# A change to a kernel

A Trainium2 kernel in raw Bass. Each change is traced through the code before it is run; then its result is given, and at the end why.

## The inputs

The reference program's inputs, by name, type and shape:

~~~text
x: float32 [2, 2048, 512]
cond_1024: float32 [2, 512]
itok_BxS_2_50255: int32 [2, 2048]
L0_cond_W: float32 [512, 1024]
L0_cond_b: float32 [512]
L0_cond_alpha: float32 [512]
L1_cond_time_maa_k: float32 [512]
L1_cond_time_maa_r: float32 [512]
L1_cond_w_recept: float32 [512, 512]
L1_cond_w_key: float32 [16, 512, 1024]
L1_cond_w_value: float32 [16, 1024, 512]
L2_cond_W_z: float32 [512, 512]
L2_cond_U_z: float32 [512, 512]
L2_cond_C_z: float32 [512, 512]
L2_cond_b_z: float32 [512]
L2_cond_W_r: float32 [512, 512]
L2_cond_U_r: float32 [512, 512]
L2_cond_C_r: float32 [512, 512]
L2_cond_b_r: float32 [512]
L2_cond_W: float32 [512, 512]
L2_cond_U: float32 [512, 512]
L2_cond_C: float32 [512, 512]
L2_cond_b: float32 [512]
L3_cond_base_layer: float32 [512, 512]
L3_cond_w1: float32 [512, 512]
L3_cond_b1: float32 [512]
L3_cond_w2: float32 [512, 8192]
L3_cond_b2: float32 [8192]
L3_cond_ln_g: float32 [512]
L3_cond_ln_b: float32 [512]
~~~

## The kernel

This version passes the check below. Parts that the changes do not touch are left out, as marked.

~~~python
import concourse.bass as bass
from concourse import mybir
from contextlib import ExitStack
F32 = mybir.dt.float32
BF16 = mybir.dt.bfloat16
I32 = mybir.dt.int32
ALU = mybir.AluOpType
ACT = mybir.ActivationFunctionType
AX_X = mybir.AxisListType.X
P = 128
B = 2
T = 2048
D = 512
NG = 4
KC = D // P
S = KC * B
TC = 256
NCH = T // TC
TOKC = TC * B
# ... lines 20 to 34 stand in the diff
LN_EPS = 1e-5
NPIECE = 2 * D * RANK // D
HASH = 5099 % E
def clear_semaphores(nc, sems):
    with nc.Block() as block:
        @block.vector
        def _(dve):
            for sem in sems:
                dve.sem_clear(sem)
def steps8(t, n):
    return t[:, n * S:(n + 1) * S]
def grouped(t):
    return t.rearrange("p (c b) -> p c b", b=B)
def turned(t):
    return t[:, 0:P].rearrange("p (c r) -> p c r", c=KC)[:, :, 0:B]
def wait_alone(k, engine, sem, value):
    engine.wait_ge(sem, value)
    engine.sem_inc(k.passed, 1)
def matvec(pe, bank, w, h):
    for k in range(KC):
        for j in range(NG):
            last = pe.matmul(bank[32 * j:32 * j + B, 0:P], h[:, k, :], w[:, k, j * P:(j + 1) * P],
# ... lines 57 to 64 left out
def conditioning(nc, k, dram):
    with ExitStack() as ctx:
        sb = lambda n, s, d=F32: ctx.enter_context(nc.sbuf_tensor(n, s, d))
        sem = lambda n: ctx.enter_context(nc.semaphore(n))
# ... lines 69 to 76 left out
        ones = sb("ones", [P, P])
        cen = sb("centred", [P, S])
        sq = sb("squares", [P, S])
# ... lines 80 to 82 left out
        hid = sb("hidden", [P, S])
        loads, loads2, low_loaded = sem("c_loads"), sem("c_base"), sem("c_low")
        w2_in = [sem("c_w2_even"), sem("c_w2_odd")]
        xw_ps, xw_ready = sem("c_xw_ps"), sem("c_xw_ready")
        xw_out = [sem("c_xw_out_even"), sem("c_xw_out_odd")]
        v, pes, acts, lowps, lowuse = sem("c_dve"), sem("c_pe"), sem("c_act"), sem("c_lowps"), sem("c_lowuse")
# ... lines 89 to 91 left out
        def _(sp):
# ... lines 93 to 98 left out
            with sp.Fori(0, NPIECE // 2) as i:
                for s in range(2):
                    sp.wait_ge(xw_ready, 2 * i + s + 1)
                    sp.dma_start(w2[:, s], dram["w2"][:, bass.ds(2 * i + s, 1)].rearrange("p o k n -> p (o k) n")).then_inc(w2_in[s], 16)
# ... lines 103 to 113 left out
        def _(dve):
            n = [0]
            def step(ins):
                n[0] += 1
                ins.then_inc(v, 1)
                dve.wait_ge(v, n[0])
# ... lines 120 to 145 left out
            with dve.Fori(0, NPIECE // 2) as i:
                for s in range(2):
                    dve.wait_ge(xw_ps, 2 * i + s + 3)
                    dve.wait_ge(xw_out[s], 16 * i + 16)
                    dve.tensor_tensor(xw[:, s], bank[6 + s][0:B, :], b2[:, s], ALU.add).then_inc(xw_ready, 1)
            dve.wait_ge(loads2, 16)
            for b in range(B):
                for c in range(KC):
                    dve.wait_ge(lowps, b * KC + c + 1)
                    dve.tensor_tensor(k.layer[:, b, c, :], base[:, c, :], bank[(b * KC + c) % 2][:, :], ALU.add).then_inc(lowuse, 1)
            dve.wait_ge(lowuse, B * KC)
        @block.scalar
        def _(act):
# ... lines 159 to 161 left out
            act.activation(hid[:], hp[:], ACT.Gelu).then_inc(acts, 1)
            act.sem_inc(xw_out[0], 16)
            act.sem_inc(xw_out[1], 16)
            with act.Fori(0, NPIECE // 2) as i:
                for s in range(2):
                    act.wait_ge(xw_ready, 2 * i + s + 3)
                    act.dma_start(dram["xw"][:, bass.ds(2 * i + s, 1), :].rearrange("b o n -> b (o n)"), xw[:, s]).then_inc(xw_out[s], 16)
        @block.tensor
        def _(pe):
            def over_features(out, lhs, rhs):
                for c in range(KC):
                    last = pe.matmul(out, lhs(c), rhs(c), start=(c == 0), stop=(c == KC - 1))
                return last
            pe.sem_inc(xw_ps, 2)
# ... lines 176 to 178 left out
            over_features(bank[0][:, 0:2], lambda c: ones[:], lambda c: cond[:, c, :]).then_inc(pes, 1)
            pe.wait_ge(v, 6)
            over_features(bank[1][:, 0:2], lambda c: ones[:], lambda c: grouped(sq[:])[:, c, :]).then_inc(pes, 1)
            for g in range(3):
                for o in range(KC):
                    last = over_features(bank[2 + g][:, o * B:(o + 1) * B], lambda c: cw[:, g, c, o, :], lambda c: cond[:, c, :])
                last.then_inc(pes, 1)
            pe.wait_ge(v, 14)
            for o in range(KC):
                last = over_features(bank[5][:, o * B:(o + 1) * B], lambda c: w1[:, c, o, :], lambda c: grouped(ae[:])[:, c, :])
            last.then_inc(pes, 1)
            pe.wait_ge(acts, 2)
            with pe.Fori(0, NPIECE // 2) as i:
                for s in range(2):
                    pe.wait_ge(w2_in[s], 32 * i + 32)
                    pe.wait_ge(xw_ready, 2 * i + s + 1)
                    over_features(bank[6 + s][0:B, :], lambda c: grouped(hid[:])[:, c, :], lambda c: w2[:, s, c, :]).then_inc(xw_ps, 1)
# ... lines 196 to 202 left out
def routing(nc, k, dram):
    with ExitStack() as ctx:
        sb = lambda n, s, d=F32: ctx.enter_context(nc.sbuf_tensor(n, s, d))
        sem = lambda n: ctx.enter_context(nc.semaphore(n))
        tok = sb("tok", [P, NT], I32)
        ei = sb("expert_i", [P, NT], I32)
        ef = sb("expert", [P, NT])
        iota_e = sb("iota_e", [P, E], I32)
        iota_n = sb("iota_n", [P, NT], I32)
        iota_ef = sb("iota_ef", [P, E])
        trash = sb("trash", [P, NT])
        hot = sb("one_hot", [P, NT, E])
        tot = sb("totals", [P, NT, E])
        run = [sb("run_a", [P, NT, E]), sb("run_b", [P, NT, E])]
        pos = sb("pos", [P, NT])
# ... lines 218 to 236 stand in the diff
            pool.iota(iota_n[:], pattern=[[P, NT]], base=E * CAP, channel_multiplier=1).then_inc(made, 1)
            pool.memset(upto[:], 1.0).then_inc(made, 1)
            pool.memset(k.ident[:], 0.0).then_inc(made, 1)
            pool.memset(ones[:], 1.0).then_inc(made, 1)
            pool.memset(zeros[:], 0.0).then_inc(made, 1)
            pool.wait_ge(made, 6)
            pool.affine_select(out=upto[:], in_=upto[:], pattern=[[1, P]], compare_op=ALU.is_ge, fill=0.0, base=0, channel_multiplier=-1).then_inc(made, 1)
            pool.affine_select(out=k.ident[:], in_=k.ident[:], pattern=[[-1, P]], compare_op=ALU.not_equal, fill=1.0, base=0, channel_multiplier=1).then_inc(made, 1)
        @block.vector
        def _(dve):
            n = [0]
            def step(ins):
                n[0] += 1
                ins.then_inc(v, 1)
                dve.wait_ge(v, n[0])
            dve.wait_ge(tok_in, 16)
            dve.wait_ge(made, 6)
            step(dve.tensor_scalar(ei[:], tok[:], E - 1, None, ALU.bitwise_and))
            step(dve.tensor_scalar(ei[:], ei[:], HASH, None, ALU.mult))
            step(dve.tensor_scalar(ei[:], ei[:], E - 1, None, ALU.bitwise_and))
            step(dve.tensor_copy(ef[:], ei[:]))
            step(dve.tensor_copy(iota_ef[:], iota_e[:]))
            step(dve.tensor_copy(trash[:], iota_n[:]))
            step(dve.tensor_tensor(hot[:], ef[:].unsqueeze(2).to_broadcast([P, NT, E]), iota_ef[:].unsqueeze(1).to_broadcast([P, NT, E]), ALU.is_equal))
            dve.wait_ge(counted, 1)
            step(dve.tensor_copy(tot[:].rearrange("p n e -> p (n e)"), k.banks[1][:, :]))
            step(dve.tensor_copy(run[0][:], tot[:]))
            a = 0
            d = 1
            while d < NT:
                step(dve.tensor_copy(run[1 - a][:, 0:d], run[a][:, 0:d]))
# ... lines 268 to 280 stand in the diff
            step(dve.tensor_copy(k.put[:], dif[:]))
            step(dve.tensor_scalar(slot[:], slot[:], -float(E * CAP), None, ALU.add))
# ... lines 283 to 288 stand in the diff
            pe.wait_ge(v, 7)
# ... lines 290 to 295 stand in the diff
    tag = k.next_run()
    with ExitStack() as ctx:
        sb = lambda n, s, d=F32: ctx.enter_context(nc.sbuf_tensor(n + tag, s, d))
        sems = []
        def sem(n):
            sems.append(ctx.enter_context(nc.semaphore(n + tag)))
            return sems[-1]
        loads, ready = sem("s_loads"), sem("s_ready")
        if with_l:
            wh = sb("l_wh", [P, KC, D])
            wz = sb("l_wz", [P, KC, KC, P])
            vecs = sb("l_b_alpha", [P, 2, KC])
            leak = sb("leak", [P, S])
# ... lines 309 to 311 left out
            warm = sb("warm", [P, D], BF16)
            tl = sb("l_t", [P, P])
            pl, gl, gx, hl, up = (sb(n, [P, S]) for n in ("l_pre", "l_gate", "l_gate_x", "l_h_leak", "l_update"))
            l_proj, l_projected, l_staged, l_ps, l_pre, l_gate, l_chain, l_h, l_added = (sem("l_" + n) for n in (
                "proj", "projected", "staged", "ps", "pre", "gate", "chain", "h", "added"))
            bl = k.banks[7]
        if with_g:
# ... lines 319 to 323 left out
            pz, pr, ph, gz, gr, gh, rh, zh, keep = (sb(n, [P, S]) for n in (
                "pre_z", "pre_r", "pre_h", "gate_z", "gate_r", "cand", "rh", "z_cand", "keep_h"))
            g_proj, g_projected, g_staged, g_added = (sem("g_" + n) for n in ("proj", "projected", "staged", "added"))
            r_ps, z_ps, h_ps, pre_r, pre_z, pre_h, r_gate, z_gate, cand, rh_ready, g_chain, g_h = (sem("g_" + n) for n in (
# ... lines 328 to 342 left out
        def _(pe):
            pe.wait_ge(loads, n_loads)
            pe.wait_ge(ready, 1)
            with pe.Fori(0, CM) as c:
                if with_l:
                    for o in range(KC):
                        if with_g:
                            pe.wait_ge(g_projected, c * (3 * KC) + KC)
                        for q in range(KC):
                            last = pe.matmul(k.banks[o][:, :], wz[:, q, o, :], chunk_steps(k.A, leaky * CM + c)[:, :, q, :],
                                             start=(q == 0), stop=(q == KC - 1))
                        last.then_inc(l_proj, 1)
                if with_g:
                    for g in range(3):
                        for o in range(KC):
# ... lines 358 to 360 left out
                            for q in range(KC):
                                last = pe.matmul(k.banks[o][:, :], wg[:, g, q, o, :], chunk_steps(k.A, gru * CM + c)[:, :, q, :],
# ... lines 363 to 381 left out
        def _(act):
# ... lines 383 to 386 left out
            with act.Fori(0, CM) as c:
# ... lines 388 to 394 left out
                if with_g:
                    act.wait_ge(g_added, c * (2 * NBLK) + 2)
                    for g in range(3):
                        for o in range(KC):
                            act.wait_ge(g_proj, c * (3 * KC) + g * KC + o + 1)
                            for b in range(B):
                                last = act.activation(xg[:, g].rearrange("p (t c b) -> p t c b", c=KC, b=B)[:, :, o, b],
# ... lines 402 to 424 left out
        def _(pool):
# ... lines 426 to 443 left out
            with pool.Fori(0, CM) as c:
# ... lines 445 to 454 left out
                with pool.Fori(0, NBLK - 1) as i:
                    for half, a, b in halves():
# ... lines 457 to 461 left out
                        if with_g:
                            pool.tensor_copy(g_ring[:, :, a:b], xg[:, :, bass.ds(ahead, HB * S)]).then_inc(g_staged, 1)
# ... lines 464 to 466 left out
        def _(dve):
            if with_l:
# ... lines 469 to 473 left out
                dve.sem_inc(l_h, 1)
            if with_g:
                for t in (bz, br, bh):
                    dve.memset(t[:, 0:P], 0.0)
                dve.sem_inc(g_h, 1)
# ... lines 479 to 485 left out
            def pre_activation(bank, t, x, out, ps, st, chain, links, done):
# ... lines 487 to 489 left out
                dve.tensor_tensor(grouped(out[:]), turned(t), grouped(x), ALU.add).then_inc(done, 1)
            with dve.Fori(0, CM) as c:
                with dve.Fori(0, NBLK) as i:
                    for u in range(U):
                        st = c * TC + i * U + u
                        if with_l:
# ... lines 496 to 498 left out
                            dve.tensor_tensor(hl[:], steps8(k.h_leaky, (u - 1) % U), leak[:], ALU.mult).then_inc(l_chain, 1)
# ... lines 500 to 505 left out
                        if with_l:
                            dve.wait_ge(l_gate, st + 1)
                            dve.tensor_tensor(gx[:], gl[:], steps8(x_ring, u), ALU.mult).then_inc(l_chain, 1)
                            dve.wait_ge(l_chain, 4 * st + 3)
                            dve.tensor_tensor(up[:], gx[:], hl[:], ALU.add).then_inc(l_chain, 1)
                        if with_g:
                            dve.wait_ge(r_gate, st + 1)
                            dve.tensor_tensor(rh[:], gr[:], h, ALU.mult).then_inc(rh_ready, 1)
                            pre_activation(bz, tz, steps8(g_ring[:, Z], u), pz, z_ps, st, g_chain, 5 * st + 2, pre_z)
                            dve.wait_ge(z_gate, st + 1)
                            dve.scalar_tensor_tensor(keep[:], gz[:], -1.0, h, ALU.add, ALU.mult).then_inc(g_chain, 1)
                            pre_activation(bh, th, steps8(g_ring[:, H], u), ph, h_ps, st, g_chain, 5 * st + 4, pre_h)
                            dve.wait_ge(cand, st + 1)
                            dve.tensor_tensor(zh[:], gz[:], gh[:], ALU.mult).then_inc(g_chain, 1)
                            dve.wait_ge(g_chain, 5 * st + 5)
                            if u % HB == 0:
                                dve.wait_ge(g_added, (c * NBLK + i) * 2 + u // HB + 1)
                            dve.tensor_tensor(steps8(k.h_gru, u), zh[:], keep[:], ALU.subtract).then_inc(g_h, 1)
    clear_semaphores(nc, sems)
def experts(nc, k, dram, m):
    tag = k.next_run()
    with ExitStack() as ctx:
        sb = lambda n, s, d=F32: ctx.enter_context(nc.sbuf_tensor(n + tag, s, d))
        sems = []
        def sem(n):
# ... lines 531 to 541 stand in the diff
            rows = c1.enter_context(nc.sbuf_tensor("rows" + tag, [P, TPC, D], F32))
            put = [c1.enter_context(nc.sbuf_tensor(f"put{n}" + tag, [P, 1], I32)) for n in range(TPC)]
            block = c1.enter_context(nc.Block())
            @block.sync
            def _(sp):
                sp.dma_start(maa[:], dram["maa"]).then_inc(maa_in, 16)
                for s in range(2):
                    sp.dma_start(key[s][:], dram["w_key"][s]).then_inc(w_in[s], 16)
                    sp.dma_start(val[s][:], dram["w_value"][s]).then_inc(w_in[s], 16)
            @block.vector
            def _(dve):
                dve.wait_ge(maa_in, 16)
                dve.sem_inc(mixed, 1)
                with dve.Fori(0, CM) as c:
                    now = chunk_steps(k.A, m * CM + c)
                    dve.tensor_copy(k.before[:, bass.ds((m * CM + c + 1) * S, S)], k.A[:, bass.ds((m * CM + c + 1) * (TC * S), S)]).then_inc(shifted, 1)
                    minus_previous(dve, dx, k, now, m * CM + c).then_inc(shifted, 1)
                    dve.wait_ge(shifted, 2 * c + 2)
                    dve.wait_ge(rows_t, c * TPC + TPC)
                    for o in range(KC):
                        last = dve.scalar_tensor_tensor(xk[:, o].rearrange("p b t -> p t b"), dx[:, :, o, :], maa[:, 0, o:o + 1],
                                                 now[:, :, o, :], ALU.mult, ALU.add)
                    last.then_inc(mixed, 1)
                    dve.wait_ge(mixed, c + 2)
                    wait_alone(k, dve, rows_free, c + 1)
                    for n in range(TPC):
                        last = dve.tensor_copy(put[n][:], k.put[:, bass.ds((m * CM + c) * TH + (n // TH) * (NT // B) + n % TH, 1)])
                    last.then_inc(idx_ready, 1)
            @block.tensor
            def _(pe):
                pe.sem_inc(rows_t, TPC)
                with pe.Fori(0, CM) as c:
                    pe.wait_ge(mixed, c + 2)
                    for n in range(TPC):
                        pe.wait_ge(rows_ready, c * TPC + n + 1)
                        for o in range(KC):
                            last = pe.transpose(k.banks[n][:, o * P:(o + 1) * P], xk[:, o, n // TH, (n % TH) * P:(n % TH + 1) * P], k.ident[:])
                        last.then_inc(rows_t, 1)
            @block.scalar
            def _(act):
                act.sem_inc(rows_ready, TPC)
                with act.Fori(0, CM) as c:
                    act.wait_ge(rows_free, c + 1)
                    for n in range(TPC):
                        act.wait_ge(rows_t, c * TPC + n + 1 + TPC)
                        act.activation(rows[:, n, :], k.banks[n][:, :], ACT.Copy).then_inc(rows_ready, 1)
            @block.gpsimd
            def _(pool):
                pool.sem_inc(rows_free, 1)
                with pool.Fori(0, CM) as c:
                    pool.wait_ge(idx_ready, c + 1)
# ... lines 593 to 679 stand in the diff
    with ExitStack() as ctx:
        sb = lambda n, s, d=F32: ctx.enter_context(nc.sbuf_tensor(n + tag, s, d))
        sems = []
        def sem(n):
            sems.append(ctx.enter_context(nc.semaphore(n + tag)))
            return sems[-1]
        maa = sb("maa_again", [P, 2, KC])
        wr = sb("w_recept", [P, KC, KC, P])
        dx = sb("dxr", [P, TC, KC, B])
        xr = sb("xr", [P, KC, TOKC])
        r = sb("recept", [P, KC, TC, B])
        get = [sb(f"get{n}", [P, 1], I32) for n in range(TPC)]
        y = sb("y_rows", [P, TPC, D])
# ... lines 693 to 699 stand in the diff
            sp.dma_start(maa[:], dram["maa"]).then_inc(loads, 16)
            sp.dma_start(wr[:], dram["w_recept"]).then_inc(loads, 16)
        @block.vector
        def _(dve):
            dve.wait_ge(loads, 32)
            dve.sem_inc(mulled, TPC)
            with dve.Fori(0, CM) as i:
                now = chunk_steps(k.A, m * CM + i)
                wait_alone(k, dve, yt_ps, i * TPC + TPC)
                for n in range(TPC):
                    last = dve.tensor_copy(get[n][:], k.get[:, bass.ds((m * CM + i) * TH + (n // TH) * (NT // B) + n % TH, 1)])
                last.then_inc(idx_ready, 1)
                minus_previous(dve, dx, k, now, m * CM + i).then_inc(shifted, 1)
                dve.wait_ge(shifted, i + 1)
                dve.wait_ge(r_ps, i * KC + KC)
                for o in range(KC):
                    last = dve.scalar_tensor_tensor(xr[:, o].rearrange("p (t b) -> p t b", b=B), dx[:, :, o, :], maa[:, 1, o:o + 1],
                                                    now[:, :, o, :], ALU.mult, ALU.add)
                last.then_inc(mixed, 1)
                dve.wait_ge(r_ready, i * KC + 2 * KC)
                for n in range(TPC):
                    b, h = n // TH, n % TH
                    dve.wait_ge(yt_ps, i * TPC + n + 1 + TPC)
                    dve.tensor_tensor(ry[:, n], r[:, :, h * P:(h + 1) * P, b], k.banks[4 + n][:, :].rearrange("p (c t) -> p c t", c=KC), ALU.mult).then_inc(mulled, 1)
                    dve.wait_ge(mulled, i * TPC + n + 1 + TPC)
                    here = k.A[:, bass.ds(S + (m * CM + i) * (TC * S) + h * (P * S), P * S)].rearrange("p (t c b) -> p c t b", c=KC, b=B)[:, :, :, b]
                    dve.tensor_tensor(here, here, ry[:, n], ALU.add).then_inc(added, 1)
                dve.wait_ge(added, (i + 1) * TPC)
        @block.tensor
        def _(pe):
            pe.wait_ge(loads, 32)
            pe.sem_inc(yt_ps, TPC)
            pe.sem_inc(r_ps, KC)
            with pe.Fori(0, CM) as i:
                pe.wait_ge(mixed, i + 1)
                pe.wait_ge(r_ready, i * KC + KC)
                for o in range(KC):
                    for q in range(KC):
# ... lines 738 to 744 stand in the diff
                    last.then_inc(yt_ps, 1)
        @block.scalar
        def _(act):
            act.sem_inc(r_ready, KC)
            with act.Fori(0, CM) as i:
                act.wait_ge(mulled, i * TPC + TPC)
                for o in range(KC):
                    act.wait_ge(r_ps, i * KC + o + 1 + KC)
                    act.activation(r[:, o].rearrange("p t b -> p (t b)"), k.banks[o][:, :], ACT.Sigmoid).then_inc(r_ready, 1)
        @block.gpsimd
        def _(pool):
            with pool.Fori(0, CM) as i:
                pool.wait_ge(idx_ready, i + 1)
# ... lines 758 to 764 stand in the diff
        sem = lambda n: ctx.enter_context(nc.semaphore(n))
        o_sb = [ctx.enter_context(nc.sbuf_tensor(f"out_sb{s}", [P, TC * S], F32)) for s in range(2)]
        out_ps, out_ready = sem("o_ps"), sem("o_ready")
        stored = [sem("o_stored0"), sem("o_stored1")]
        block = ctx.enter_context(nc.Block())
        @block.tensor
        def _(pe):
            with pe.Fori(0, NCH) as c:
                for o in range(KC):
                    pe.wait_ge(out_ready, c * KC + o + 1)
                    for b in range(B):
                        for q in range(KC):
                            last = pe.matmul(k.banks[o][:, b * TC:(b + 1) * TC], k.layer[:, b, q, o * P:(o + 1) * P],
                                             chunk_steps(k.A, c)[:, :, q, b], start=(q == 0 and b == 0), stop=(q == KC - 1),
                                             skip_group_check=True)
                    last.then_inc(out_ps, 1)
        @block.vector
        def _(dve):
            dve.sem_inc(out_ready, KC)
            dve.sem_inc(stored[0], 16)
            dve.sem_inc(stored[1], 16)
            with dve.Fori(0, NCH // 2) as i:
                for s in range(2):
                    c = 2 * i + s
                    dve.wait_ge(stored[s], 16 * i + 16)
                    for o in range(KC):
                        dve.wait_ge(out_ps, c * KC + o + 1)
                        dve.scalar_tensor_tensor(o_sb[s][:].rearrange("p (t c b) -> p b t c", c=KC, b=B)[:, :, :, o],
                                                 chunk_steps(k.A, c)[:, :, o, :].rearrange("p t b -> p b t"), 2.0,
                                                 k.banks[o][:, :].rearrange("p (b t) -> p b t", b=B), ALU.mult, ALU.add).then_inc(out_ready, 1)
        @block.sync
        def _(sp):
            with sp.Fori(0, NCH // 2) as i:
                for s in range(2):
                    c = 2 * i + s
                    sp.wait_ge(out_ready, c * KC + 2 * KC)
                    sp.dma_start(out[:, bass.ds(c * (TC * S), TC * S)], o_sb[s][:]).then_inc(stored[s], 16)
# ... lines 802 to 808 left out
def cond_resid_program(nc, dram, out):
    dram["xw"] = nc.dram_tensor("adapter_rows", (B, NPIECE, D), F32, kind="Internal").ap()
    dram["expert_in"] = nc.dram_tensor("expert_in", (E * CAP + NTOK, D), F32, kind="Internal").ap()
    dram["expert_out"] = nc.dram_tensor("expert_out", (E * CAP + 1, D), F32, kind="Internal").ap()
    with ExitStack() as ctx:
        k = Kept()
        keep = lambda n, s, d=F32: ctx.enter_context(nc.sbuf_tensor(n, s, d))
        k.A = keep("acts", [P, (T + 1) * S])
        k.layer = keep("layer", [P, B, KC, D])
        k.vg = keep("gru_const", [P, 3, S])
        k.bgru = keep("gru_bias", [P, 3, KC])
        k.ident = keep("ident", [P, P])
        k.h_leaky = keep("h_leaky", [P, U * S])
        k.h_gru = keep("h_gru", [P, U * S])
# ... lines 823 to 845 stand in the diff
    import numpy as np
    import concourse.bacc as bacc
    from concourse.bass_utils import run_bass_kernel_spmd
    def features_first(a, *axes):
        a = np.ascontiguousarray(a)
        for ax in sorted((x % a.ndim for x in axes), reverse=True):
            s = a.shape
            a = a.reshape(s[:ax] + (4, 4, 32) + s[ax + 1:])
            a = np.moveaxis(a, ax + 1, ax)
            a = a.reshape(s[:ax] + (4, 128) + s[ax + 1:])
        return a
    def moving(w):
        return np.ascontiguousarray(features_first(w, 0).transpose(1, 0, 2))
    def stationary(w):
        return np.ascontiguousarray(features_first(w, 0, 1).transpose(1, 0, 2, 3))
    def vector(v):
        return features_first(v, 0).T
# ... lines 863 to 869 stand in the diff
    b2 = a["L3_cond_b2"].reshape(2, 4, 4, 32, RANK).transpose(0, 4, 2, 1, 3).reshape(1, NPIECE * D)
    arrays = {
        "x": x.reshape(P, T * S),
        "cond": features_first(a["cond_1024"], 1).transpose(2, 1, 0).reshape(P, S),
        "tok": a["itok_BxS_2_50255"].reshape(NT, P).T,
        "wh": moving(w0[:, :D].T),
        "wz": stationary(w0[:, D:].T),
        "l0v": np.stack([vector(a["L0_cond_b"]), vector(a["L0_cond_alpha"])], 1),
        "maa": np.stack([vector(a["L1_cond_time_maa_k"]), vector(a["L1_cond_time_maa_r"])], 1),
        "w_recept": stationary(a["L1_cond_w_recept"].T),
        "w_key": wk,
        "w_value": wv,
        "ug": np.stack([moving(a["L2_cond_" + n]) for n in ("U_z", "U_r", "U")]),
# ... lines 883 to 885 left out
        "base": stationary(a["L3_cond_base_layer"]).reshape(P, KC, D),
        "w1": stationary(a["L3_cond_w1"]),
        "w2": w2,
        "b2": np.broadcast_to(b2, (B, NPIECE * D)),
# ... lines 890 to 893 left out
    dram = {n[3:]: nc.dram_tensor(n, v.shape, mybir.dt.from_np(v.dtype), kind="ExternalInput").ap() for n, v in arrays.items()}
# ... lines 895 to 898 left out
~~~

## The check

Each version is built for the chip and then run in the instruction-level simulator with its race detector on. The run must end, and the outputs must be finite and agree with the reference within bounds. A version can fail by a data race, a semaphore race, a deadlock, NaN or inf, wrong values, a read of memory that it has not written, or a refusal by the build. The simulator fills memory that was never written with NaN and refuses most reads of bytes that still belong to an earlier tile.

## Change 1, to the kernel above

~~~diff
--- before.py
+++ after.py
@@ -20,15 +20,17 @@
 U = 32
 HB = U // 2
 NBLK = TC // U
-NM = 2
+NM = 4
 CM = NCH // NM
 E = 16
 F = 1024
 FC = F // P
 CAP = B * T // E
-SC = CAP // P
+PASSES = CAP // P
+FH = F // 512
 NTOK = B * T
 NT = NTOK // P
+Q = NT // B // NM
 TPC = TOKC // P
 TH = TC // P
 RANK = 8
@@ -218,19 +220,24 @@
         keep = sb("keep", [P, NT])
         slot = sb("slot", [P, NT])
         dif = sb("dif", [P, NT])
+        rank = sb("rank", [P, NT])
+        late = sb("late", [P, NT])
+        pairs = sb("pairs_f", [1, 2 * NM])
         upto = sb("upto", [P, P])
         ones = sb("r_ones", [P, P])
         zeros = sb("r_zeros", [P, D])
-        tok_in, made, v, counted, zero_out = sem("r_tok"), sem("r_made"), sem("r_dve"), sem("r_counted"), sem("r_zero_out")
+        tok_in, made, v, counted, late_made, late_counted, zero_out = (sem("r_" + n) for n in (
+            "tok", "made", "dve", "counted", "late_made", "late_counted", "zero_out"))
         block = ctx.enter_context(nc.Block())
         @block.sync
         def _(sp):
             sp.dma_start(tok[:], dram["tok"]).then_inc(tok_in, 16)
             sp.wait_ge(made, 6)
-            for n in range(E * SC):
+            for n in range(E * PASSES):
                 sp.dma_start(dram["expert_in"][n * P:(n + 1) * P, :], zeros[:]).then_inc(zero_out, 16)
+                sp.dma_start(dram["expert_out"][n * P:(n + 1) * P, :], zeros[:]).then_inc(zero_out, 16)
             sp.dma_start(dram["expert_out"][E * CAP:E * CAP + 1, :], zeros[0:1, :]).then_inc(zero_out, 16)
-            sp.wait_ge(zero_out, 16 * (E * SC + 1))
+            sp.wait_ge(zero_out, 16 * (2 * E * PASSES + 1))
         @block.gpsimd
         def _(pool):
             pool.iota(iota_e[:], pattern=[[1, E]], base=0, channel_multiplier=0).then_inc(made, 1)
@@ -268,13 +275,35 @@
                 step(dve.tensor_tensor(run[1 - a][:, d:NT], run[a][:, d:NT], run[a][:, 0:NT - d], ALU.add))
                 a = 1 - a
                 d *= 2
-            step(dve.tensor_tensor(tot[:], run[a][:], tot[:], ALU.subtract))
-            step(dve.tensor_tensor(tot[:], tot[:], k.banks[0][:, :].rearrange("p (n e) -> p n e", e=E), ALU.add))
-            step(dve.tensor_tensor(tot[:], tot[:], hot[:], ALU.mult))
-            step(dve.tensor_reduce(pos[:], tot[:], AX_X, ALU.add))
+            within = k.banks[0][:, :].rearrange("p (n e) -> p n e", e=E)
+            def place(out, before):
+                step(dve.tensor_tensor(before[:], before[:], within, ALU.add))
+                step(dve.tensor_tensor(before[:], before[:], hot[:], ALU.mult))
+                step(dve.tensor_reduce(out[:], before[:], AX_X, ALU.add))
+            step(dve.tensor_tensor(run[a][:], run[a][:], tot[:], ALU.subtract))
+            place(pos, run[a])
             step(dve.tensor_scalar(keep[:], pos[:], float(CAP), None, ALU.is_le))
-            step(dve.tensor_scalar(slot[:], ef[:], float(CAP), -1.0, ALU.mult, ALU.add))
-            step(dve.tensor_tensor(slot[:], slot[:], pos[:], ALU.add))
+            tiles = lambda t: t[:].rearrange("p (g q) e -> p g q e", q=Q)
+            a = 0
+            d = 1
+            step(dve.tensor_copy(run[0][:], tot[:]))
+            while d < Q:
+                step(dve.tensor_copy(tiles(run[1 - a])[:, :, 0:d], tiles(run[a])[:, :, 0:d]))
+                step(dve.tensor_tensor(tiles(run[1 - a])[:, :, d:Q], tiles(run[a])[:, :, d:Q], tiles(run[a])[:, :, 0:Q - d], ALU.add))
+                a = 1 - a
+                d *= 2
+            for q in range(Q):
+                step(dve.tensor_tensor(tiles(run[1 - a])[:, NM:2 * NM, q], tiles(run[a])[:, NM:2 * NM, q], tiles(run[a])[:, 0:NM, Q - 1], ALU.add))
+            step(dve.tensor_copy(run[1 - a][:, 0:NT // B], run[a][:, 0:NT // B]))
+            a = 1 - a
+            step(dve.tensor_tensor(run[a][:], run[a][:], tot[:], ALU.subtract))
+            place(rank, run[a])
+            step(dve.tensor_scalar(late[:], rank[:], float(P), None, ALU.is_gt))
+            step(dve.tensor_scalar(slot[:], ef[:], float(P), -1.0, ALU.mult, ALU.add))
+            step(dve.tensor_tensor(slot[:], slot[:], rank[:], ALU.add))
+            step(dve.tensor_scalar(dif[:], late[:], float((E - 1) * P), None, ALU.mult))
+            step(dve.tensor_tensor(slot[:], slot[:], dif[:], ALU.add))
+            dve.tensor_tensor(late[:], late[:], keep[:], ALU.mult).then_inc(late_made, 1)
             step(dve.tensor_tensor(dif[:], slot[:], trash[:], ALU.subtract))
             step(dve.tensor_tensor(dif[:], dif[:], keep[:], ALU.mult))
             step(dve.tensor_tensor(dif[:], dif[:], trash[:], ALU.add))
@@ -283,6 +312,13 @@
             step(dve.tensor_tensor(slot[:], slot[:], keep[:], ALU.mult))
             step(dve.tensor_scalar(slot[:], slot[:], float(E * CAP), None, ALU.add))
             step(dve.tensor_copy(k.get[:], slot[:]))
+            dve.wait_ge(late_counted, 1)
+            step(dve.tensor_reduce(pairs[:].rearrange("p (b m) -> p b m", b=B),
+                                   k.banks[2][0:1, 0:NT].rearrange("p (b m q) -> p b m q", b=B, m=NM), AX_X, ALU.add))
+            step(dve.tensor_tensor(pairs[:, 0:NM], pairs[:, 0:NM], pairs[:, NM:2 * NM], ALU.add))
+            step(dve.tensor_scalar(pairs[:, 0:NM], pairs[:, 0:NM], 1.0, None, ALU.min))
+            step(dve.tensor_scalar(pairs[:, 0:NM], pairs[:, 0:NM], float(E // 2), float(E // 2), ALU.mult, ALU.add))
+            step(dve.tensor_copy(k.pairs[:], pairs[:, 0:NM]))
         @block.tensor
         def _(pe):
             pe.wait_ge(made, 8)
@@ -290,6 +326,8 @@
             flat = hot[:].rearrange("p n e -> p (n e)")
             pe.matmul(k.banks[0][:, :], upto[:], flat, start=True, stop=True)
             pe.matmul(k.banks[1][:, :], ones[:], flat, start=True, stop=True).then_inc(counted, 1)
+            pe.wait_ge(late_made, 1)
+            pe.matmul(k.banks[2][:, 0:NT], ones[:], late[:], start=True, stop=True).then_inc(late_counted, 1)
 def recurrences(nc, k, dram, leaky, gru):
     Z, R, H = range(3)
     with_l, with_g = leaky is not None, gru is not None
@@ -531,11 +569,11 @@
             sems.append(ctx.enter_context(nc.semaphore(n + tag)))
             return sems[-1]
         maa = sb("maa", [P, 2, KC])
-        key = [sb(f"w_key{s}", [P, KC, FC, P]) for s in range(2)]
+        key = [sb(f"w_key{s}", [P, KC, F]) for s in range(2)]
         val = [sb(f"w_value{s}", [P, FC, D]) for s in range(2)]
         w_in = [sem(f"m_w_in{s}") for s in range(2)]
-        maa_in, shifted, mixed, rows_t, rows_ready, idx_ready, scattered, rows_free = (sem("m_" + n) for n in (
-            "maa_in", "shifted", "mixed", "rows_t", "rows_ready", "idx_ready", "scattered", "rows_free"))
+        maa_in, shifted, mixed, rows_t, rows_ready, idx_ready, rows_free = (sem("m_" + n) for n in (
+            "maa_in", "shifted", "mixed", "rows_t", "rows_ready", "idx_ready", "rows_free"))
         with ExitStack() as c1:
             dx = c1.enter_context(nc.sbuf_tensor("dx" + tag, [P, TC, KC, B], F32))
             xk = c1.enter_context(nc.sbuf_tensor("xk" + tag, [P, KC, B, TC], F32))
@@ -593,87 +631,103 @@
                     for n in range(TPC):
                         wait_alone(k, pool, rows_ready, c * TPC + n + 1 + TPC)
                         pool.indirect_dma_start(out=dram["expert_in"][:, :], out_offset=bass.IndirectOffsetOnAxis(ap=put[n][:, 0:1], axis=0),
-                                                in_=rows[:, n, :], in_offset=None).then_inc(scattered, 16)
-                    pool.wait_ge(scattered, 16 * TPC * (c + 1))
+                                                in_=rows[:, n, :], in_offset=None).then_inc(k.scattered, 16)
+                    wait_alone(k, pool, k.scattered, 16 * TPC * (m * CM + c + 1))
                     pool.sem_inc(rows_free, 1)
         with ExitStack() as c2:
-            xin = [c2.enter_context(nc.sbuf_tensor(f"xin{s}" + tag, [P, SC, D], F32)) for s in range(2)]
-            xt = c2.enter_context(nc.sbuf_tensor("xt" + tag, [P, KC, CAP], F32))
-            rel = [c2.enter_context(nc.sbuf_tensor(f"relu{s}" + tag, [P, CAP], F32)) for s in range(2)]
-            hid = c2.enter_context(nc.sbuf_tensor("hid" + tag, [P, FC, CAP], F32))
-            yo = c2.enter_context(nc.sbuf_tensor("yo" + tag, [P, SC, D], F32))
+            sb2 = lambda n, s: c2.enter_context(nc.sbuf_tensor(n + tag, s, F32))
+            xin = [sb2(f"xin{s}", [P, D]) for s in range(2)]
+            xt = sb2("xt", [P, KC, P])
+            rel = [sb2(f"relu{h}", [P, 512]) for h in range(FH)]
+            sq = [sb2(f"hidden_rows{h}", [P, 512]) for h in range(FH)]
+            hid = sb2("hidden", [P, FC, P])
+            yo = [sb2(f"yo{s}", [P, D]) for s in range(2)]
             x_in = [sem(f"m_x_in{s}") for s in range(2)]
-            turned_ps, xt_ready, key_ps, rel_ready, hid_ready, val_ps, yo_ready, y_out = (
+            y_out = [sem(f"m_y_out{s}") for s in range(2)]
+            x_ps, xt_ready, key_ps, rel_ready, sq_ready, hid_ps, hid_ready, val_ps, yo_ready = (
                 sem("m_" + n) for n in (
-                    "turned_ps", "xt_ready", "key_ps", "rel_ready", "hid_ready", "val_ps", "yo_ready", "y_out"))
+                    "x_ps", "xt_ready", "key_ps", "rel_ready", "sq_ready", "hid_ps", "hid_ready", "val_ps", "yo_ready"))
             block = c2.enter_context(nc.Block())
+            def pairs_of(engine):
+                return engine.value_load(k.pairs[0:1, bass.ds(m, 1)], min_val=E // 2, max_val=PASSES * E // 2)
+            def slots(name, item):
+                return dram[name][bass.ds(item * P, P), :]
             @block.sync
             def _(sp):
+                pairs = pairs_of(sp)
                 for s in range(2):
-                    sp.dma_start(xin[s][:], dram["expert_in"][s * CAP:(s + 1) * CAP, :].rearrange("(s p) d -> p s d", p=P)).then_inc(x_in[s], 16)
-                with sp.Fori(0, E // 2 - 1) as i:
+                    sp.dma_start(xin[s][:], slots("expert_in", s)).then_inc(x_in[s], 16)
+                with sp.Fori(0, pairs - 1) as i:
                     for s in range(2):
-                        sp.wait_ge(val_ps, (2 * i + s + 2) * SC)
-                        nxt = 2 * i + s + 2
-                        sp.dma_start(key[s][:], dram["w_key"][bass.ds(nxt, 1)].rearrange("e p a b c -> (e p) a b c")).then_inc(w_in[s], 16)
-                        sp.dma_start(val[s][:], dram["w_value"][bass.ds(nxt, 1)].rearrange("e p a b -> (e p) a b")).then_inc(w_in[s], 16)
-                        sp.dma_start(xin[s][:], dram["expert_in"][bass.ds(nxt * CAP, CAP), :].rearrange("(s p) d -> p s d", p=P)).then_inc(x_in[s], 16)
+                        item = 2 * i + s + 2
+                        sp.wait_ge(val_ps, 2 * i + s + 1)
+                        sp.dma_start(key[s][:], dram["w_key"][bass.ds(item % E, 1)].rearrange("e p a b -> (e p) a b")).then_inc(w_in[s], 16)
+                        sp.dma_start(val[s][:], dram["w_value"][bass.ds(item % E, 1)].rearrange("e p a b -> (e p) a b")).then_inc(w_in[s], 16)
+                        sp.dma_start(xin[s][:], slots("expert_in", item)).then_inc(x_in[s], 16)
             @block.tensor
             def _(pe):
-                pe.sem_inc(key_ps, FC)
-                pe.sem_inc(val_ps, SC)
-                with pe.Fori(0, E // 2) as i:
+                pairs = pairs_of(pe)
+                with pe.Fori(0, pairs) as i:
                     for s in range(2):
-                        e = 2 * i + s
+                        item = 2 * i + s
                         pe.wait_ge(x_in[s], 16 * i + 16)
-                        pe.wait_ge(xt_ready, e * SC + SC)
-                        for h in range(SC):
+                        for o in range(KC):
+                            last = pe.transpose(k.banks[0][:, o * P:(o + 1) * P], xin[s][:, o * P:(o + 1) * P], k.ident[:])
+                        last.then_inc(x_ps, 1)
+                        pe.wait_ge(w_in[s], 32 * i + 32)
+                        pe.wait_ge(xt_ready, item + 1)
+                        for h in range(FH):
+                            pe.wait_ge(rel_ready, item * FH + h + 1)
                             for o in range(KC):
-                                last = pe.transpose(k.banks[h][:, o * P:(o + 1) * P], xin[s][:, h, o * P:(o + 1) * P], k.ident[:])
-                            last.then_inc(turned_ps, 1)
-                        pe.wait_ge(w_in[s], 32 * i + 32)
-                        pe.wait_ge(xt_ready, e * SC + 2 * SC)
+                                last = pe.matmul(k.banks[1 + h][:, :], xt[:, o, :], key[s][:, o, h * 512:(h + 1) * 512], start=(o == 0), stop=(o == KC - 1))
+                            last.then_inc(key_ps, 1)
+                        for h in range(FH):
+                            pe.wait_ge(sq_ready, item * FH + h + 1)
+                            pe.wait_ge(hid_ready, item * FH + h + 1)
+                            for f in range(KC):
+                                last = pe.transpose(k.banks[3 + h][:, f * P:(f + 1) * P], sq[h][:, f * P:(f + 1) * P], k.ident[:])
+                            last.then_inc(hid_ps, 1)
+                        pe.wait_ge(yo_ready, item + 1)
                         for f in range(FC):
-                            pe.wait_ge(rel_ready, e * FC + f + 1)
-                            for o in range(KC):
-                                last = pe.matmul(k.banks[2 + f % 2][:, 0:CAP], key[s][:, o, f, :], xt[:, o, :], start=(o == 0), stop=(o == KC - 1))
-                            last.then_inc(key_ps, 1)
-                        pe.wait_ge(hid_ready, e * FC + FC + 2)
-                        pe.wait_ge(yo_ready, e * SC + SC)
-                        for h in range(SC):
-                            for f in range(FC):
-                                last = pe.matmul(k.banks[4 + h][:, :], hid[:, f, h * P:(h + 1) * P], val[s][:, f, :], start=(f == 0), stop=(f == FC - 1))
-                            last.then_inc(val_ps, 1)
+                            if f % KC == 0:
+                                pe.wait_ge(hid_ready, item * FH + f // KC + 1 + FH)
+                            last = pe.matmul(k.banks[5][:, :], hid[:, f, :], val[s][:, f, :], start=(f == 0), stop=(f == FC - 1))
+                        last.then_inc(val_ps, 1)
             @block.scalar
             def _(act):
-                act.sem_inc(rel_ready, 2)
-                with act.Fori(0, E) as e:
-                    for f in range(FC):
-                        act.wait_ge(key_ps, e * FC + f + 1 + FC)
-                        act.wait_ge(hid_ready, e * FC + f + 1)
-                        act.activation(rel[f % 2][:], k.banks[2 + f % 2][:, 0:CAP], ACT.Relu).then_inc(rel_ready, 1)
-                    act.wait_ge(yo_ready, e * SC + 2 * SC)
-                    act.dma_start(dram["expert_out"][bass.ds(e * CAP, CAP), :].rearrange("(s p) d -> p s d", p=P), yo[:]).then_inc(y_out, 16)
-                act.wait_ge(y_out, 16 * (E + 1))
+                pairs = pairs_of(act)
+                act.sem_inc(rel_ready, FH)
+                with act.Fori(0, pairs) as i:
+                    for s in range(2):
+                        item = 2 * i + s
+                        for h in range(FH):
+                            act.wait_ge(key_ps, item * FH + h + 1)
+                            act.activation(rel[h][:], k.banks[1 + h][:, :], ACT.Relu).then_inc(rel_ready, 1)
+                        act.wait_ge(yo_ready, item + 2)
+                        act.dma_start(slots("expert_out", item), yo[s][:]).then_inc(y_out[s], 16)
+                for s in range(2):
+                    wait_alone(k, act, y_out[s], pairs * 16 + 16)
             @block.vector
             def _(dve):
-                dve.sem_inc(xt_ready, SC)
-                dve.sem_inc(hid_ready, 2)
-                dve.sem_inc(yo_ready, SC)
-                dve.sem_inc(y_out, 16)
-                with dve.Fori(0, E) as e:
-                    dve.wait_ge(key_ps, e * FC + FC)
-                    for h in range(SC):
-                        dve.wait_ge(turned_ps, e * SC + h + 1)
-                        dve.tensor_copy(xt[:, :, h * P:(h + 1) * P], k.banks[h][:, :].rearrange("p (c t) -> p c t", c=KC)).then_inc(xt_ready, 1)
-                    dve.wait_ge(val_ps, e * SC + SC)
-                    for f in range(FC):
-                        dve.wait_ge(rel_ready, e * FC + f + 1 + 2)
-                        dve.tensor_tensor(hid[:, f, :], rel[f % 2][:], rel[f % 2][:], ALU.mult).then_inc(hid_ready, 1)
-                    dve.wait_ge(y_out, 16 * e + 16)
-                    for h in range(SC):
-                        dve.wait_ge(val_ps, e * SC + h + 1 + SC)
-                        dve.tensor_copy(yo[:, h, :], k.banks[4 + h][:, :]).then_inc(yo_ready, 1)
+                pairs = pairs_of(dve)
+                dve.sem_inc(hid_ready, FH)
+                dve.sem_inc(yo_ready, 1)
+                for s in range(2):
+                    dve.sem_inc(y_out[s], 16)
+                with dve.Fori(0, pairs) as i:
+                    for s in range(2):
+                        item = 2 * i + s
+                        dve.wait_ge(x_ps, item + 1)
+                        dve.tensor_copy(xt[:].rearrange("p c t -> p (c t)"), k.banks[0][:, :]).then_inc(xt_ready, 1)
+                        for h in range(FH):
+                            dve.wait_ge(rel_ready, item * FH + h + 1 + FH)
+                            dve.tensor_tensor(sq[h][:], rel[h][:], rel[h][:], ALU.mult).then_inc(sq_ready, 1)
+                        for h in range(FH):
+                            dve.wait_ge(hid_ps, item * FH + h + 1)
+                            dve.tensor_copy(hid[:, h * KC:(h + 1) * KC].rearrange("p f t -> p (f t)"), k.banks[3 + h][:, :]).then_inc(hid_ready, 1)
+                        dve.wait_ge(y_out[s], 16 * i + 16)
+                        dve.wait_ge(val_ps, item + 1)
+                        dve.tensor_copy(yo[s][:], k.banks[5][:, :]).then_inc(yo_ready, 1)
     clear_semaphores(nc, sems)
 def combine(nc, k, dram, m):
     tag = k.next_run()
@@ -693,7 +747,6 @@
         ry = sb("r_times_y", [P, TPC, KC, P])
         loads, shifted, mixed, r_ps, r_ready, idx_ready, yt_ps, mulled, added = (sem("g_" + n) for n in (
             "loads", "shifted", "mixed", "r_ps", "r_ready", "idx_ready", "yt_ps", "mulled", "added"))
-        gathered = [sem(f"g_gathered{n}") for n in range(TPC)]
         block = ctx.enter_context(nc.Block())
         @block.sync
         def _(sp):
@@ -738,7 +791,7 @@
                         last = pe.matmul(k.banks[o][:, :], wr[:, q, o, :], xr[:, q, :], start=(q == 0), stop=(q == KC - 1))
                     last.then_inc(r_ps, 1)
                 for n in range(TPC):
-                    pe.wait_ge(gathered[n], 16 * i + 16)
+                    pe.wait_ge(k.gathered[n], 16 * (m * CM + i) + 16)
                     pe.wait_ge(mulled, i * TPC + n + 1)
                     for o in range(KC):
                         last = pe.transpose(k.banks[4 + n][:, o * P:(o + 1) * P], y[:, n, o * P:(o + 1) * P], k.ident[:])
@@ -758,7 +811,7 @@
                 wait_alone(k, pool, yt_ps, i * TPC + TPC)
                 for n in range(TPC):
                     pool.indirect_dma_start(out=y[:, n, :], out_offset=None, in_=dram["expert_out"][:, :],
-                                            in_offset=bass.IndirectOffsetOnAxis(ap=get[n][:, 0:1], axis=0)).then_inc(gathered[n], 16)
+                                            in_offset=bass.IndirectOffsetOnAxis(ap=get[n][:, 0:1], axis=0)).then_inc(k.gathered[n], 16)
     clear_semaphores(nc, sems)
 def adapted_output(nc, k, dram, out):
     with ExitStack() as ctx:
@@ -823,23 +876,21 @@
         k.before = keep("before", [P, (NCH + 1) * S])
         k.put = keep("put", [P, NT], I32)
         k.get = keep("get", [P, NT], I32)
+        k.pairs = keep("pairs", [1, NM], I32)
         k.banks = [ctx.enter_context(nc.psum_tensor(f"bank{n}", [P, 512], F32)) for n in range(8)]
         k.passed = ctx.enter_context(nc.semaphore("passed"))
+        k.scattered = ctx.enter_context(nc.semaphore("scattered"))
+        k.gathered = [ctx.enter_context(nc.semaphore(f"gathered{n}")) for n in range(TPC)]
         k.x_loaded = ctx.enter_context(nc.semaphore("x_loaded"))
         conditioning(nc, k, dram)
         routing(nc, k, dram)
         recurrences(nc, k, dram, 0, None)
         experts(nc, k, dram, 0)
         combine(nc, k, dram, 0)
-        if NM == 2:
-            recurrences(nc, k, dram, 1, 0)
-            experts(nc, k, dram, 1)
-            combine(nc, k, dram, 1)
-        else:
-            with nc.Fori(1, NM) as m:
-                recurrences(nc, k, dram, m, m - 1)
-                experts(nc, k, dram, m)
-                combine(nc, k, dram, m)
+        with nc.Fori(1, NM) as m:
+            recurrences(nc, k, dram, m, m - 1)
+            experts(nc, k, dram, m)
+            combine(nc, k, dram, m)
         recurrences(nc, k, dram, None, NM - 1)
         adapted_output(nc, k, dram, out)
 def kernel(**inputs):
@@ -863,7 +914,7 @@
     a = {n: np.asarray(v) for n, v in inputs.items()}
     w0 = a["L0_cond_W"]
     x = features_first(a["x"], 2).transpose(3, 1, 2, 0)
-    wk = features_first(a["L1_cond_w_key"], 1).reshape(E, KC, P, FC, P).transpose(0, 2, 1, 3, 4)
+    wk = features_first(a["L1_cond_w_key"], 1).transpose(0, 2, 1, 3)
     wv = features_first(a["L1_cond_w_value"], 2).reshape(E, FC, P, KC * P).transpose(0, 2, 1, 3)
     w2 = features_first(a["L3_cond_w2"], 0).reshape(KC, P, 2, KC, KC, 32, RANK)
     w2 = w2.transpose(1, 2, 6, 0, 4, 3, 5).reshape(P, NPIECE, KC, D)
~~~

### Trace

1. The hunks in order.
   - Constants: NM 2→4, so CM = 8/4 = 2. PASSES = 256/128 = 2, FH = 2, Q = 32/2/4 = 4.
   - Routing storage and SP: `rank`, `late`, `pairs`, two new semaphores, and zeroing of all of `expert_out`.
   - Routing DVE: `place`, a second grouped prefix, a new `slot` formula, `late_made`, `k.pairs`.
   - Routing PE: one matmul into bank 2.
   - Experts: `key` becomes [P, KC, F]. `scattered` moves to `k`. The FFN is rewritten over 128-row items with banks 0 to 5 and a run-time trip count.
   - Combine: `gathered` moves to `k` with cumulative waits.
   - Program: `nc.Fori(1, NM)` replaces the unrolled branch. Host: `wk` has a new layout.

2. Zeroing. The loop runs 32 times with two DMAs per trip, and one more follows: 65 DMAs. The wait is `16 * (2 * E * PASSES + 1)` = 1040 = 16·65, the full total. Rows 0..4095 of both tensors and row 4096 of `expert_out` are written before routing ends. The source `zeros` is guarded by `made` ≥ 6, which covers the six first-stage Pool results.

3. `pos`. Formerly `tot` was overwritten; now `run[a]` takes `run[a] - tot`, and `tot` survives for the second scan. `place` adds `within` (bank 0), masks by `hot` and reduces. Each is a `step`, which waits on its own completion. The value of `pos` is unchanged.

4. `rank`. With Q = 4, `tiles` gives 8 groups g = b·4 + m. Pass d=1 writes q=0 by copy and q=1..3 by add; pass d=2 copies q=0..1 and adds q=2..3. After two passes a = 0. The q loop writes groups 4..7 of `run[1]` from groups 4..7 of `run[0]` plus the q=3 total of groups 0..3. The copy fills tiles 0..15. All 32 tiles of `run[1]` are then current. Subtracting `tot` and adding `within` gives a 1-based rank inside the quarter. Earlier tokens of the same quarter are a subset of earlier tokens overall, so rank ≤ pos ≤ 256 for a kept token.

5. Does `slot` stay unique and in range? Rank 1 gives e·128; rank 128 gives e·128+127. Rank 129 is late, and 15·128 is added: e·128 + 128 + 1920 = 2048 + e·128, the first row of item 16+e. Rank 256 for e=15 gives 4095. Dropped tokens go to `trash` or to row 4096, both inside the tensors. Reuse of slots between quarters is safe in value, because each `get` reads only slots its own quarter scattered.

6. `late` and the count. The product in `late` increments `late_made` without a `step`; later DVE work does not read `late`, and PE waits for `late_made`. Its inputs were completed by earlier steps. The matmul fills bank 2, columns 0..31, and DVE waits `late_counted`. Bank 0 and bank 1 readers do not share bank 2, so no collision is possible there. The reduction over q gives [1, 2, 4]; the batches are added; min 1; ·8 + 8 gives 8 or 16. Only kept late tokens count, so 8 pairs are enough when none exists.

7. Operand legality. The grouped scan has three free dims, of which the last two are contiguous runs. The Trainium skill describes an operand as a start address plus a 4-D step/count layout with the partition count apart, so the shape fits. Each new DVE instruction has at most one PSUM tensor input: `place` has `before` in SBUF and `within` in PSUM.

8. Who fills `k.pairs` before `value_load`? The last routing step writes it as int32; the loads sit in a later `nc.Block`, in the second block of `experts`. The values 8 and 16 lie within `min_val`/`max_val`. Whether the builder lowers `item % E` and a register trip count cannot be read from these lines; nothing printed speaks against them.

9. SP against PE. Items 0 and 1 are loaded up front; weights 0 and 1 come from the first block, so `w_in[s]` reaches 32. Trip i waits `val_ps` ≥ 2i+s+1, the end of item 2i+s, then refills `key[s]`, `val[s]`, `xin[s]`. PE has by then finished every read of those three and passed its waits on both semaphores. PE's middle trip i=3 waits 128 on `w_in` and 64 on `x_in`: four full rounds. With 16 pairs SP's last trip i=14 gives items 30 and 31, rows up to 4095, weights 14 and 15.

10. Bank 0 and `xt`. PE passes `xt_ready` ≥ item+1 before the next item's transposes, so bank 0 has been drained. DVE overwrites `xt` after `x_ps` of the next item, which PE issues after the previous key matmuls. The Trainium skill's TensorE page states that matmuls complete in program order, so this order holds for completion as well.

11. Banks 1 and 2, `rel`, `sq`. Start: `rel_ready` = 2, so h=0 needs 1 and h=1 needs 2. Item 1, h=0 needs 3, the first Relu of item 0. Could ACT overwrite `rel[h]` while DVE squares it? Right before each Relu ACT waits `key_ps`. PE reaches the next item's key matmuls only after `sq_ready` for both halves of the present item, so the squares are done. `sq[h]` is rewritten after DVE's own `hid_ps` waits.

12. Banks 3 and 4, `hid`, bank 5. Item 0 needs `hid_ready` 1 and 2, given by the seed 2. Item 1 needs 3 and 4, the two copies of item 0. The value matmuls wait item·2 + 3 and + 4, this item's copies. `hid` is rewritten only after the next `hid_ps`, behind the previous value matmuls on PE. Bank 5: `yo_ready` seed 1 serves item 0; item 1 needs 2, the copy of item 0.

13. Outputs. DVE waits `y_out[s]` ≥ 16i+16: 16 is its own seed, 32 the first store. Two slots have two semaphores, with one store in flight on each. ACT ends with `pairs * 16 + 16`, all stores plus the seed. PE, DVE and ACT run the same trip count, so no counter is left short.

14. Kept semaphores. `k.scattered`: quarter 0 waits 64 then 128; quarter 3 waits 16·4·7 and 16·4·8 = 512, matching four scatters per trip with no clear. `k.gathered[n]`: quarter 3 ends at 16·8 = 128. Each is met in full before the next round's DMAs: `rows_free` and `yt_ps` gate those.

15. Layouts and space. `wk` becomes (E, P, KC, F), matching `key`; hidden column h·512 + f·128 + p becomes chunk 4h+f, matching `wv`. Output rows have the feature order of `wv`. The second experts block shrinks (`hid` 8 KiB to 4 KiB, `xin` and `yo` smaller); routing grows by small tiles.

16. The run-time `m` in `recurrences` reaches `chunk_steps(k.A, leaky * CM + c)` and similar expressions; its deciding helper lines are left out. The state tiles `k.h_leaky` and `k.h_gru` live outside the loop.

17. No printed line yields a fault. The riskiest new access is ACT's write of `rel[h]`; `pe.wait_ge(sq_ready, item * FH + h + 1)` before the next key matmuls closes it. The remaining doubt is builder support for run-time trip counts and the unseen recurrence lines. The forecast is a pass.

Verdict before the run: it passes the check (chance of passing: 73 in 100).

### Result

The version passed the check.

## Why change 1 passed

A near version failed with a semaphore race:

~~~text
SemaphoreRace: Pool (I-8698) drains, which waits for semaphore $205 m_scattered_run5 to reach 256, the software DGE's count for the DMAs it queued on it, but the semaphore is at 128 after being decremented or cleared without a dma_reset: on hardware Pool is still waiting (dma_reset the semaphore before clearing it).
~~~

From that version to this one:

~~~diff
--- before.py
+++ after.py
@@ -573,6 +573,6 @@
         val = [sb(f"w_value{s}", [P, FC, D]) for s in range(2)]
         w_in = [sem(f"m_w_in{s}") for s in range(2)]
-        maa_in, shifted, mixed, rows_t, rows_ready, idx_ready, scattered, rows_free = (sem("m_" + n) for n in (
-            "maa_in", "shifted", "mixed", "rows_t", "rows_ready", "idx_ready", "scattered", "rows_free"))
+        maa_in, shifted, mixed, rows_t, rows_ready, idx_ready, rows_free = (sem("m_" + n) for n in (
+            "maa_in", "shifted", "mixed", "rows_t", "rows_ready", "idx_ready", "rows_free"))
         with ExitStack() as c1:
             dx = c1.enter_context(nc.sbuf_tensor("dx" + tag, [P, TC, KC, B], F32))
@@ -632,6 +632,6 @@
                         wait_alone(k, pool, rows_ready, c * TPC + n + 1 + TPC)
                         pool.indirect_dma_start(out=dram["expert_in"][:, :], out_offset=bass.IndirectOffsetOnAxis(ap=put[n][:, 0:1], axis=0),
-                                                in_=rows[:, n, :], in_offset=None).then_inc(scattered, 16)
-                    pool.wait_ge(scattered, 16 * TPC * (c + 1))
+                                                in_=rows[:, n, :], in_offset=None).then_inc(k.scattered, 16)
+                    wait_alone(k, pool, k.scattered, 16 * TPC * (m * CM + c + 1))
                     pool.sem_inc(rows_free, 1)
         with ExitStack() as c2:
@@ -748,5 +748,4 @@
         loads, shifted, mixed, r_ps, r_ready, idx_ready, yt_ps, mulled, added = (sem("g_" + n) for n in (
             "loads", "shifted", "mixed", "r_ps", "r_ready", "idx_ready", "yt_ps", "mulled", "added"))
-        gathered = [sem(f"g_gathered{n}") for n in range(TPC)]
         block = ctx.enter_context(nc.Block())
         @block.sync
@@ -793,5 +792,5 @@
                     last.then_inc(r_ps, 1)
                 for n in range(TPC):
-                    pe.wait_ge(gathered[n], 16 * i + 16)
+                    pe.wait_ge(k.gathered[n], 16 * (m * CM + i) + 16)
                     pe.wait_ge(mulled, i * TPC + n + 1)
                     for o in range(KC):
@@ -813,5 +812,5 @@
                 for n in range(TPC):
                     pool.indirect_dma_start(out=y[:, n, :], out_offset=None, in_=dram["expert_out"][:, :],
-                                            in_offset=bass.IndirectOffsetOnAxis(ap=get[n][:, 0:1], axis=0)).then_inc(gathered[n], 16)
+                                            in_offset=bass.IndirectOffsetOnAxis(ap=get[n][:, 0:1], axis=0)).then_inc(k.gathered[n], 16)
     clear_semaphores(nc, sems)
 def adapted_output(nc, k, dram, out):
@@ -881,4 +880,6 @@
         k.banks = [ctx.enter_context(nc.psum_tensor(f"bank{n}", [P, 512], F32)) for n in range(8)]
         k.passed = ctx.enter_context(nc.semaphore("passed"))
+        k.scattered = ctx.enter_context(nc.semaphore("scattered"))
+        k.gathered = [ctx.enter_context(nc.semaphore(f"gathered{n}")) for n in range(TPC)]
         k.x_loaded = ctx.enter_context(nc.semaphore("x_loaded"))
         conditioning(nc, k, dram)
~~~

The riskiest place is the loop `with nc.Fori(1, NM) as m:`, whose body now runs three times with the same semaphores and ends `experts` and `combine` with `clear_semaphores(nc, sems)`.

In the near version `scattered` was in that list. One quarter queues 16·4·2 = 128 increments on it. On the body's second trip the software DGE's count is 256, while the cleared semaphore has reached only 128. Those are the two numbers in the message about `m_scattered_run5`, which says Pool "is still waiting". The deciding rule comes from the message: a semaphore that software-DGE DMAs increment, and that such DMAs will increment again after the clear, must have a dma_reset before it is cleared.

This version keeps `k.scattered` and `k.gathered` outside `sems`, so nothing printed clears them, and counts on: `wait_alone(k, pool, k.scattered, 16 * TPC * (m * CM + c + 1))` ends at 16·4·8 = 512, and `16 * (m * CM + i) + 16` ends at 128. `gathered` had the same shape in the near version; its failure there is not run.

In the kernel before change 1 each call had its own tagged semaphores and was written out separately. They were cleared after their call's only run, and no printed line uses them again under their names, which likely kept them safe.

On a chip. No chip run of this version is shown, and a pass in the simulator leaves that open.

The trace in hindsight. The forecast was right. Step 14 decided it: its counts (64, 128, 448, 512, and 128 for the gathers) are correct and it notes "with no clear", but it does not say that a clear inside the loop would break the software DGE's count, which is the real risk.

Step 5: "each `get` reads only slots its own quarter scattered" is false for dropped tokens; they read row 4096, which routing zeroes. Step 15: "`xin` and `yo` smaller" is false for `yo`: two tiles of 2 KiB equal the former 4 KiB. The block still shrinks, from 26 to 22 KiB.

Step 16 rested on left-out lines. The pass settles the doubts of steps 8 and 17 about the build taking `item % E` and run-time trip counts.

To carry over. When a body that issues Pool (software-DGE) DMAs moves into a run-time loop, check whether the semaphores those DMAs increment are cleared inside it without a dma_reset. If they are kept uncleared instead, recount every wait across all trips.
